# A change to a kernel

A Trainium2 kernel in raw Bass. Each change is traced through the code before it is run; then its result is given, and at the end why.

## The inputs

The reference program's inputs, by name, type and shape:

~~~text
x: float32 [6250, 128]
src: int32 [106250]
dst: int32 [106250]
edge_attr_64: float32 [106250, 64]
edge_weight: float32 [106250]
L0_gnn_We1: float32 [64, 128]
L0_gnn_be1: float32 [128]
L0_gnn_We2: float32 [128, 128]
L0_gnn_be2: float32 [128]
L0_gnn_Wt: float32 [1, 128]
L0_gnn_bt: float32 [128]
L0_gnn_Wn1: float32 [256, 128]
L0_gnn_bn1: float32 [128]
L0_gnn_Wn2: float32 [128, 128]
L0_gnn_bn2: float32 [128]
~~~

## The kernel

This version passes the check below. Parts that the changes do not touch are left out, as marked.

~~~python
from contextlib import ExitStack
import concourse.bass as bass
from concourse import mybir
ALU = mybir.AluOpType
ACT = mybir.ActivationFunctionType
AX_X = mybir.AxisListType.X
F32 = mybir.dt.float32
BF16 = mybir.dt.bfloat16
I32 = mybir.dt.int32
DVE_ENGINE = mybir.EngineType.DVE
PE_ENGINE = mybir.EngineType.PE
ACT_ENGINE = mybir.EngineType.Activation
SP_ENGINE = mybir.EngineType.SP
P = 128
TILES = 4
GE = TILES * P
SG = 4
SE = SG * GE
W = 64
EPS = 1e-5
NEWTON = 3
NEWTON_START = 0x5f375a86
RSTD_STEPS = 3 + 3 * NEWTON
ROOT_BY = 8.0 / 3.0
BT = 4
XCH = 2
RING = 4
PAIR = 2
PE2 = PAIR * GE
EF_LAG, MSG_LAG, H_LAG, SUM_LAG, ADD_LAG, SUPER_LAG = 1, 2, 3, 3, 4, 6
RAW, RAW_BEFORE = 8, 4
ORDER = [0, 2, 1, 3]
# ... lines 33 to 44 stand in the diff
    SUPERS = 1 + E // SE
    G = SUPERS * SG
    SHARED = SUPERS * SE - E
    PAIRS = G // PAIR
    BODY = 4
    SLOTS = PAIR * BODY
    TURNS = SUPERS // 2
    FIRST_TURN = -(-(SPARE.stop + MSG_LAG) // BODY)
    SPAN_TABLES = 4
    SUFFIX_STEPS = next(n for n in range(16) if 1 << n >= SUPERS)
    STEPS = PAIRS + SUPER_LAG - 1
    ROWS = [P, G - P]
    BN = BT * P
    FULL = N // BN
    LAST = N - FULL * BN
    BLOCKS = [(P, BT)] * FULL + [(LAST, 1)]
    CHUNKS = FULL // XCH
    JOBS = BLOCKS + [(P, BT)] * RAW_BEFORE
    ZERO = -(-(N + W) // len(BLOCKS))
    assert C == P and F == 64 and E % SE and SUPERS % 2 == 0 and P < G <= 2 * P
    assert FULL % XCH == 0 and 0 < LAST <= P and 0 < SHARED <= GE
    assert TILES * C == BT * C and BT * C == BN and RAW == 2 * SG == SLOTS and RAW_BEFORE == SG
    table = nc.dram_tensor("node_table", (N, C), F32).ap()
    spans_dram = nc.dram_tensor("spans_dram", (G, 2), I32).ap()
    with ExitStack() as ctx:
        def sb(name, shape, dt=F32):
            return ctx.enter_context(nc.sbuf_tensor(name, shape, dt))
        def psum(name, shape):
            return ctx.enter_context(nc.psum_tensor(name, shape, F32))
        def sem(name):
            return ctx.enter_context(nc.semaphore(name))
        ident = sb("ident", [P, P])
        window_ids = sb("window_ids", [P, W])
        split_ids = sb("split_ids", [P, W1 // IDS, IDS + 1])
        we1 = sb("we1", [P, C])
        we2 = sb("we2", [P, C])
        wn1 = sb("wn1", [P, 2, C])
        wn2 = sb("wn2", [P, C])
        be1_c, be2_c, wt_c, bt_c = (sb(n, [P, 1]) for n in ("be1_c", "be2_c", "wt_c", "bt_c"))
        bn1_all = sb("bn1_all", [P, C])
        bn2_all = sb("bn2_all", [P, C])
        x_sb = sb("x_sb", [P, len(BLOCKS), BT * C])
        staged_own = sb("staged_own", [P, 3, BT * C])
        raw_own = sb("raw_own", [P, RAW - RAW_BEFORE, GE])
        acc = sb("acc", [P, 2, N + W])
        sums, counts = acc[:, 0, :], acc[:, 1, :]
        zero_c = sb("zero_c", [P, 1])
        eps_c, eps_root = sb("eps_c", [P, 1]), sb("eps_root", [P, 1])
        src_rows = sb("src_rows", [P, 2, GE], I32)
        dst_rows = sb("dst_rows", [P, 2, GE], I32)
        span_f = sb("span_f", [P, 2, 2])
        span_i = sb("span_i", [P, 2, 2], I32)
        src_e = sb("src_e", [P, G, TILES], I32)
        raw_e = sb("raw_e", [P, RAW, TILES], I32)
        dst_e = sb("dst_e", [P, G, TILES])
        dst_more = sb("dst_more", [P, TILES])
        spans = sb("spans", [1, G, 2], I32)
        widths = sb("widths", [1, G])
        widest = sb("widest", [1, SUPERS], I32)
        widest_all = sb("widest_all", [1, 1], I32)
        least_from = sb("least_from", [1, 2, 2 * SUPERS])
        lowest = sb("lowest", [1, SUPERS], I32)
        ea = [sb(f"ea{i}", [P, SG, TILES * F]) for i in range(2)]
        ew = [sb(f"ew{i}", [P, SG, GE]) for i in range(2)]
        eaT = sb("eaT", [P, 2, PAIR * 2 * P])
        h1 = sb("h1", [P, 2, PE2])
        tw = sb("tw", [P, 2, PE2])
        efw = sb("efw", [P, 2, PE2])
        gathered = sb("gathered", [P, SLOTS, GE])
        act_fetched = dst_rows[:, 0, 0:2 * C].bitcast(F32).rearrange("p (a c) -> p a c", c=C)
        fetched = sb("fetched", [P, 2, C])
        h = sb("h", [P, SLOTS, GE])
        onehot = sb("onehot", [P, 2, PAIR * TILES, W1])
        onehot_more = sb("onehot_more", [P, TILES, W])
        found = sb("found", [P, BODY, PAIR, 2, W])
        hits_more = sb("hits_more", [P, W])
        ids_f = h[:, 0:4, :].rearrange("p (a b) e -> p a b e", a=2)
        table_sb = ([h1[:, b // 2, b % 2 * GE:(b % 2 + 1) * GE] for b in range(RING)] + [tw[:, 0, 0:GE]]
# ... lines 123 to 130 left out
        psT = psum("psT", [P, PAIR * 2 * P])
# ... lines 132 to 139 left out
        xT_banks = [psT[:, :], psS[:, :]]
        table_banks = [psE[:, 0, :], psE[:, 1, :], psM[:, 0, :], psM[:, 1, :]]
        end_banks = [psT[:, 0:C], psE[:, 1, 0:C], psH[:, 0, 0:C], psH[:, 1, 0:C]]
# ... lines 143 to 171 left out
        eaT_ps, eaT_ready, h1_ps, h1_ready, tw_ready = (
            sem(n) for n in ("eaT_ps", "eaT_ready", "h1_ps", "h1_ready", "tw_ready"))
# ... lines 174 to 211 left out
        def wait(eng, semaphore, value):
            if not (isinstance(value, int) and value <= 0):
                eng.wait_ge(semaphore, value)
        def wait_table(eng):
            for r, n in enumerate((RING, RING, len(BLOCKS) - 2 * RING)):
                eng.wait_ge(table_out[r], 16 * n)
        def live(i, k, lag):
            return not isinstance(i, int) or 0 <= i * BODY + k - lag < PAIRS
        def upto(n):
            return min(n, PAIRS) if isinstance(n, int) else n
        def super_at(i, k):
            return i * 2 + (k - SUPER_LAG) // 2
        def super_live(i, k):
            return k % 2 == 0 and (not isinstance(i, int) or 0 <= super_at(i, k) < SUPERS)
# ... lines 226 to 290 left out
        def numbers_of(engine, p, parts):
            g = p * PAIR + PAIR - 1
            return nc.values_load_multi_w_load_instructions(
                src_rows[g % P:g % P + 1, g // P, :].rearrange("a (j p) -> a j p", j=TILES)
                [:, ORDER[TILES - 1], parts.start:parts.stop], engines=(engine,), min_val=0, max_val=N - 1,
# ... lines 296 to 304 left out
            n = p if p < SPARE.start else p - len(SPARE)
            return gather_in[n % BODY][part], n // BODY * (16 * PART[part])
        def added_for(p):
            if p >= CLOSE_FROM:
                return p - 1
            if p in SPARE:
                return RAW_BEFORE // PAIR + p - SPARE.start + 1
            return max(p - (BODY - 1) - (len(SPARE) if p < SPARE.stop + BODY else 0), 0)
        def by_group(a):
            return [a[E - SE:E].rearrange("(g e) -> g e", e=GE),
                    a[0:(P - SG) * GE].rearrange("(g e) -> g e", e=GE),
                    a[(P - SG) * GE:(G - SG) * GE].rearrange("(g e) -> g e", e=GE)]
        col, row = "(c a) -> c a", "(a c) -> a c"
        loads_first = [(wn1[:, :, :], Wn1.rearrange("(a k) c -> k a c", k=P)),
                       (bn1_all[:, :], bn1.rearrange(row, a=1).to_broadcast([P, C]))]
        loads_act = [(we1[0:F, :], We1), (we1[F:2 * F, :], We1), (be1_c[:, :], be1.rearrange(col, a=1)),
                     (we2[:, :], We2)]
        loads_sp = [(bt_c[:, :], bt.rearrange(col, a=1)), (wt_c[:, :], Wt.rearrange("a c -> c a")),
                    (be2_c[:, :], be2.rearrange(col, a=1))]
        loads_late = [(wn2[:, :], Wn2), (bn2_all[:, :], bn2.rearrange(row, a=1).to_broadcast([P, C]))]
        N_WEIGHTS = len(loads_act) + len(loads_sp)
        @block.sync
        def _(sp):
            def load_x(c):
                sp.dma_start(x_sb[:, c * XCH:(c + 1) * XCH, :],
                             x_blocks[:, c * XCH:(c + 1) * XCH, :]).then_inc(x_in[c], 16)
            def load_rows(tile, a, landed):
                last, first, second = by_group(a)
                for to, of in ((tile[0:SG, 0, :], last), (tile[SG:P, 0, :], first), (tile[0:ROWS[1], 1, :], second)):
                    sp.dma_start(to, of).then_inc(landed, 16)
            def edges_of(n):
                return (E - SE if n < 2 else (n // 2 - 1) * SE) + n % 2 * PE2
            def load_edges(n):
                of = edge_attr[bass.ds(edges_of(n), PE2), :]
                to = ea[n // 2 % 2][:, n % 2 * PAIR:(n % 2 + 1) * PAIR, :]
                if n < RAW // PAIR:
                    sp.dma_start(to, of.rearrange("(g p j) f -> p g (j f)", p=P, j=TILES)).then_inc(ea_in[n % BODY], 16)
                else:
                    sp.dma_start(to.rearrange("p g (j f) -> p (g j) f", j=TILES),
                                 of.rearrange("(t p) f -> p t f", p=P)).then_inc(ea_in[n % BODY], 16)
            def load_weights_of(n):
                sp.dma_start(ew[n // 2 % 2][:, n % 2 * PAIR:(n % 2 + 1) * PAIR, :].rearrange("p g e -> p (g e)"),
                             edge_weight[bass.ds(edges_of(n), PE2)].rearrange("(a e) -> a e", a=1).to_broadcast([P, PE2]))\
                    .then_inc(ew_in[n % BODY], 16)
            def load_raw_e(n, a, b):
                part = src[E - SE:E] if a < SG else src[0:SE]
                sp.dma_start(raw_e[:, a:b, :], part.rearrange("(g p j) -> p g j", p=P, j=TILES)
                             [:, a % SG:(b - 1) % SG + 1, :]).then_inc(raw_e_in[n], 16)
            load_raw_e(0, 0, 2)
            for c in range(CHUNKS):
                load_x(c)
                if c == 1:
                    load_raw_e(1, 2, 4)
                if c == 3:
                    load_raw_e(2, 4, 8)
                    load_rows(src_rows, src, src_in)
            sp.dma_start(x_sb[0:LAST, FULL, 0:C], x_last).then_inc(x_in[CHUNKS], 16)
            load_rows(dst_rows, dst, dst_in)
            for to, of in loads_sp:
                sp.dma_start(to, of).then_inc(weights_in, 16)
            for b, (rows, n) in enumerate(BLOCKS):
                sp.wait_ge(table_ready, b + 1)
                sp.dma_start(table_blocks[:, b, :] if b < FULL else table_last,
                             table_sb[b][0:rows, 0:n * C]).then_inc(table_out[min(b // RING, 2)], 16)
                if b == RING:
                    load_edges(0)
                    load_edges(1)
            load_weights_of(0)
            load_weights_of(1)
            sp.wait_ge(span_ready, 2)
            for r in range(2):
                sp.dma_start(spans_dram[r * P:r * P + ROWS[r], :], span_i[0:ROWS[r], r, :]).then_inc(span_out, 16)
            load_edges(2)
            load_edges(3)
            sp.wait_ge(span_out, 32)
            sp.dma_start(spans[:, :, :], spans_dram.rearrange("(a g) k -> a g k", a=1)).then_inc(spans_in, 16)
            for to, of in loads_late:
                sp.dma_start(to, of).then_inc(late_in, 16)
# ... lines 383 to 396 stand in the diff
                        .then_inc(rows_in[f % 2], 16)
            for n in range(BODY, PAIRS):
                sp.wait_ge(eaT_ps, n - BODY + 1)
                load_edges(n)
                if n == BODY:
                    sp.wait_ge(src_in, 48)
                fetch_rows(n)
                sp.wait_ge(tw_ready, n - BODY + 1)
                load_weights_of(n)
            for n in range(PAIRS, FETCHED[-1] + 4):
                fetch_rows(n)
            sp.wait_ge(last.y_done, 1)
            sp.dma_start(out_last, x_sb[0:LAST, FULL, 0:C]).then_inc(y_out, 16)
        @block.gpsimd
        def _(pool):
            pool.memset(ident[:, :], 0.0).then_inc(ident_ready, 1)
            pool.wait_ge(ident_ready, 1)
            pool.affine_select(out=ident[:, :], in_=ident[:, :], compare_op=ALU.not_equal, fill=1.0,
                               base=0, pattern=[[-1, P]], channel_multiplier=1).then_inc(ident_ready, 1)
            pool.iota(window_ids[:, :], pattern=[[1, W]], base=0, channel_multiplier=0,
                      allow_small_or_imprecise_dtypes=True).then_inc(window_ids_ready, 1)
            pool.iota(split_ids[:, :, :], pattern=[[IDS, W1 // IDS], [1, IDS + 1]], base=0, channel_multiplier=0,
                      allow_small_or_imprecise_dtypes=True).then_inc(window_ids_ready, 1)
            pool.memset(eps_c[:, :], ROOT_BY * ROOT_BY * EPS).then_inc(zero_ready, 1)
            pool.memset(zero_c[:, :], 0.0).then_inc(zero_ready, 1)
            def gather_rows(to, rows, index, landed, by=16):
                pool.indirect_dma_start(to, None, rows, bass.IndirectOffsetOnAxis(index, 0)).then_inc(landed, by)
            for g in range(RAW):
                if g % 2 == 0 and g <= SG:
                    pool.wait_ge(raw_e_in[g // 2], 16)
                for t in range(TILES):
                    gather_rows(raw_rows[g][:, t * C:(t + 1) * C], x, raw_e[:, g, ORDER[t]:ORDER[t] + 1], raw_in[g])
            pool.wait_ge(src_e_ready, 2)
            wait_table(pool)
            for p in range(RAW // PAIR, PAIRS):
                if p >= RAW // PAIR + BODY:
                    pool.wait_ge(pre_ready, added_for(p))
                    pool.nop(nofuse=True)
                for q in range(PAIR):
                    for t in range(TILES):
                        if p in FETCHED + ACT_FETCHED and q * TILES + t == PAIR * TILES - 1:
                            continue
                        if p < PAIRS - 1:
                            landed = landing(p, 0 if q * TILES + t < PART[0] else 1)[0]
                        else:
                            landed = last_gather_in[0 if q == 0 else 1 + t]
                        gather_rows(rows_of(p)[:, q, t * C:(t + 1) * C], table,
                                    src_e[:, p * PAIR + q, t:t + 1], landed,
                                    32 if p in FETCHED + ACT_FETCHED and q * TILES + t == PAIR * TILES - 2 else 16)
        @block.scalar
        def _(act):
            for to, of in loads_first:
                act.dma_start(to, of).then_inc(wn1_in, 16)
            for to, of in loads_act:
                act.dma_start(to, of).then_inc(weights_in, 16)
            act.wait_ge(zero_ready, 2)
            nc.scalar.activation(shift[:, 0:1], zero_c[:, :], ACT.Sigmoid).then_inc(full.y_done, 1)
            def zero_counts(b):
                at = slice(b * ZERO, min(N + W, (b + 1) * ZERO))
                nc.scalar.activation(counts[:, at], zero_c[:, :].to_broadcast([P, at.stop - at.start]), ACT.Copy)\
                    .then_inc(tables_zero, 1)
            for b, (rows, n) in enumerate(JOBS):
                act.wait_ge(xT_ps, b + 1)
                wait(act, table_ps, b - (RING - 1))
                nc.scalar.activation(xT[:, b % RING, 0:n, 0:rows],
                                     xT_banks[b % 2].rearrange("p (t n) -> p t n", t=BT)[:, 0:n, 0:rows],
                                     ACT.Copy).then_inc(xT_ready, 1)
                if b < len(BLOCKS):
                    zero_counts(b)
            act.wait_ge(weights_in, 16 * N_WEIGHTS)
            blocks = count_blocks(act, "act_blocks")
            act_staged = count_blocks(act, "act_staged")
            def copy_sums(g, k):
                act.wait_ge(sum_ps, g + 1)
                nc.scalar.activation(found[:, k % BODY, :, 0, :], pair_sums, ACT.Copy).then_inc(sums_ready, 1)
            def place_rows(p):
                act.wait_ge(pre_ready, p - (BODY - 1))
                to = rows_of(p)[:, PAIR - 1, (TILES - 1) * C:TILES * C]
                if p in FETCHED:
                    f = FETCHED.index(p)
                    act.wait_ge(rows_in[f % 2], (f // 2 + 1) * (16 * P))
                    nc.scalar.activation(to, fetched[:, f % 2, :], ACT.Copy).then_inc(placed, 1)
                else:
                    f = ACT_FETCHED.index(p)
# ... lines 481 to 495 stand in the diff
                        .then_inc(act_rows_in[f % 2], 16)
            def relu(at):
                return nc.scalar.activation(at, at, ACT.Relu)
            def last_step(at):
                copy_sums(PAIRS - 2, PAIRS - 2)
                act.wait_ge(last_pre, 1)
                relu(h[:, at, :]).then_inc(last_h, 1)
                for t in range(TILES):
                    act.wait_ge(last_pre, 2 + t)
                    relu(h[:, at + 1, t * C:(t + 1) * C]).then_inc(last_h, 1)
            def copy_raw(n):
                act.wait_ge(raw_xT_ps, n + 1)
                nc.scalar.activation(raw_xT, raw_bank, ACT.Copy).then_inc(raw_xT_ready, 1)
            def step(i, k):
                s = i * BODY + k
                if s >= PAIRS + 2:
                    if s == PAIRS + 2:
                        last_step((PAIRS - 1) % BODY * PAIR)
                    return
                if live(i, k, ADD_LAG):
                    copy_sums(s - ADD_LAG, k - ADD_LAG)
                if TILE < k <= TILE + BT // 2 and 1 <= i < TURNS:
                    finish_one(act, blocks, low["now"], lambda b: copy_tiles((k - TILE - 1) * 2), False)
                if live(i, k, H_LAG):
                    g = s - H_LAG
                    at = g % BODY * PAIR
                    act.wait_ge(pre_ready, g + 1)
# ... lines 523 to 532 stand in the diff
                if s == 0:
                    act.wait_ge(table_out[0], 16 * RING)
                    relu_h1(s)
                if s == 1:
                    act.wait_ge(table_out[1], 16 * RING)
                if live(i, k, 0):
                    if s < BODY:
                        for n in ([], [0], [1], [2, 3])[s]:
                            weigh(n)
                    else:
                        weigh(s)
                        fetch_rows(s)
                    if 0 < s < BODY:
                        relu_h1(s)
                if s == RAW - RAW_BEFORE - 2:
                    copy_raw(s + 1)
            def weigh(s):
                act.wait_ge(ew_in[s % BODY], s // BODY * 16 + 16)
                wait(act, efw_ready, s - 1)
                of = ew[s // 2 % 2][:, s % 2 * PAIR:(s % 2 + 1) * PAIR, :]
                to = tw[:, s % 2, :]
                if s < RAW // PAIR:
                    to = to.rearrange("c (o q i p) -> c q o i p", o=2, q=PAIR, i=2)
                    of = of.rearrange("c q (p i o) -> c q o i p", i=2, o=2)
                    parts = [(to[:, q, :, :, :], of[:, q, :, :, :]) for q in range(PAIR)]
                else:
                    parts = [(to.rearrange("c (o m p) -> c o m p", o=2, p=P),
                              of.rearrange("c q (i o p) -> c o (q i) p", i=2, o=2))]
                for to, of in parts:
                    made = nc.scalar.activation(to, of, ACT.Sigmoid, bias=bt_c[:, :], scale=wt_c[:, :])
                made.then_inc(tw_ready, 1)
            def relu_h1(s):
                act.wait_ge(h1_ps, s + 1)
                nc.scalar.activation(h1[:, s % 2, :], psH[:, :, :].rearrange("p r e -> p (r e)"), ACT.Relu,
                                     bias=be1_c[:, :]).then_inc(h1_ready, 1)
            def copy_tiles(t):
                nc.scalar.activation(y_rows[:, t:t + 2, :].rearrange("p t c -> p (t c)"), y_ps, ACT.Copy)\
                    .then_inc(y_copied, 1)
            def make_rows(room, b, tiles):
                act.wait_ge(room.shift_ready, b + 1)
                act.nop(nofuse=True)
                for t in tiles:
                    nc.scalar.activation(room.x_at(b, t, 1).rearrange("p a c -> p (a c)"), room.y[:, t, :],
                                         ACT.Identity, bias=shift[:, t:t + 1], scale=rstd[:, t:t + 1])\
                        .then_inc(room.y_done, 1)
            def make_block(b):
                make_rows(full, b, range(BT))
                store_block(b)
            def store_block(b):
                act.wait_ge(full.y_done, b * BT + (BT + full.free))
                act.dma_start(out_blocks[:, bass.ds(b, 1), :], x_sb[:, bass.ds(b, 1), :]).then_inc(y_out, 16)
            def stage(b):
                for to, of in ((staged_counts, counts), (staged_sums, sums)):
                    nc.scalar.activation(to.rearrange("c (t p) -> c t p", t=BT),
                                         of[:, bass.ds(b * BN, BN)].rearrange("c (p t) -> c t p", t=BT), ACT.Copy)\
                        .then_inc(staged, 1)
            def stage_half(b):
                nc.scalar.activation(staged_sums.rearrange("c (t p) -> c t p", t=BT)[:, BT // 2:BT, :],
                                     sums[:, bass.ds(b * BN, BN)].rearrange("c (p t) -> c t p", t=BT)[:, BT // 2:BT, :],
                                     ACT.Copy).then_inc(end_staged, 1)
            def finish(i, k):
                if k == STAGE and 1 <= i <= TURNS:
                    low["before"] = low.get("now")
                if k == STAGE and 1 <= i < TURNS:
                    act.wait_ge(acc_added, (i * BODY - ADD_LAG + 1) * PAIR)
                    low["now"] = lowest_of(ACT_ENGINE, i)
                    finish_one(act, act_staged, low["now"], stage, True)
                if k == ROWS_AT and 2 <= i <= TURNS:
                    finish_one(act, blocks, low["before"], make_block, True)
            low = {}
            straight_line(act, step, finish)
            b = act.snap(blocks, min_val=0, max_val=FULL)
            with act.If(b < FULL):
                b = act.snap(blocks, min_val=0, max_val=FULL - 1)
                nc.scalar.activation(eps_root[:, :], eps_c[:, :], ACT.Sqrt)
                act.wait_ge(acc_added, G)
                stage_half(b)
                act.wait_ge(full.moments_ready, b * BT + BT)
# ... lines 611 to 620 left out
        def _(pe):
            def transpose_ids(a, b):
                rows = ids_f[0:ROWS[b], a, b, :].rearrange("g (j p) -> g j p", j=TILES)
                for q, j in enumerate(ORDER):
                    mm = nc.tensor.transpose(ids_banks[a][b][:, q * P:q * P + ROWS[b]], rows[:, j, :],
                                             ident[0:ROWS[b], 0:ROWS[b]])
                if a == 1 and b == 0:
                    rows = ids_f[0:RAW, a, b, :].rearrange("g (p j) -> g j p", j=TILES)
                    for q, j in enumerate(ORDER):
# ... lines 630 to 672 left out
            def more_windows(m, s, k, wide):
                with pe.If(wide >= W):
                    wait(pe, efw_ready, upto(s - EF_LAG))
                    if isinstance(m, int) and m == SUPERS - 1:
# ... lines 677 to 707 left out
            def step(i, k):
# ... lines 709 to 711 left out
                raw = isinstance(i, int) and i == 0
                if k == TILE and not (isinstance(i, int) and not 1 <= i < TURNS):
# ... lines 714 to 717 left out
                if live(i, k, 0):
                    wait(pe, eaT_ready, s)
                    pe.wait_ge(ea_in[k], i * 16 + 16)
                    for q in range(PAIR):
                        for a in range(2):
                            mm = nc.tensor.transpose(psT[:, (q * 2 + a) * P:(q * 2 + a + 1) * P],
                                                     ea[k // 2][:, k % 2 * PAIR + q, a * P:(a + 1) * P], ident[:, :])
                    mm.then_inc(eaT_ps, 1)
# ... lines 726 to 732 left out
                late_sums = isinstance(i, int) and s in (SUM_LAG, PAIRS + 1)
                if not late_sums:
                    sums_step(i, k, s)
                if live(i, k, MSG_LAG):
                    g = s - MSG_LAG
                    if isinstance(i, int) and g == PAIRS - 1:
                        pe.wait_ge(pre_ready, PAIRS - 1)
                    if raw and k == MSG_LAG:
                        pe.wait_ge(dst_e_ready, 2)
                    pe.wait_ge(efw_ready, g + 1)
                    for q in range(PAIR):
                        for t in range(TILES):
                            at = t // 2 * (PAIR * 2) + q * 2 + t % 2
                            of = slice(at * P, (at + 1) * P)
                            mm = nc.tensor.matmul(psM[:, q, t * P:(t + 1) * P], efw[:, (k - MSG_LAG) % 2, of],
# ... lines 748 to 753 left out
                if live(i, k, 0):
                    follow_gathers(s, 0)
                    pe.wait_ge(eaT_ready, s + 1)
# ... lines 757 to 760 left out
                    for a in range(2):
                        mm = nc.tensor.matmul(psH[:, a, :], we1[a * F:(a + 1) * F, :],
                                              eaT[a * F:(a + 1) * F, k % 2, :], start=True, stop=True)
                    mm.then_inc(h1_ps, 1)
                if raw and k in (0, 2):
                    raw_product(k)
                if live(i, k, EF_LAG):
# ... lines 768 to 780 left out
            def sums_step(i, k, s):
                if live(i, k, SUM_LAG) and not (isinstance(i, int) and s - SUM_LAG == PAIRS - 1):
                    pe.wait_ge(h_ready, s - SUM_LAG + 1)
                if TILE <= k < TILE + BT // 2 and not (isinstance(i, int) and not 1 <= i < TURNS):
                    finish_one(pe, blocks, low["now"], lambda b: node_tiles(b, (k - TILE) * 2), k > TILE)
                if live(i, k, SUM_LAG):
                    g = s - SUM_LAG
                    if isinstance(i, int) and g == PAIRS - 1:
# ... lines 789 to 814 left out
            def follow_gathers(s, part):
                p = s - MSG_LAG
                if isinstance(p, int) and RAW // PAIR <= p < PAIRS - 1:
                    landed, count = landing(p, part)
                    pe.wait_ge(landed, count)
# ... lines 820 to 864 left out
        def _(dve):
# ... lines 866 to 871 left out
            def find_spans(b):
                for n, op in enumerate((ALU.min, ALU.max)):
# ... lines 874 to 945 left out
            def find_hits(to, dst_at):
                tiles = to.shape[1]
                return nc.vector.tensor_tensor(
                    to, window_ids[:, :].rearrange("p (a w) -> p a w", a=1).to_broadcast([P, tiles, W]),
                    dst_at.rearrange("p (t a) -> p t a", a=1).to_broadcast([P, tiles, W]), ALU.is_equal)
# ... lines 951 to 958 left out
            def more_windows(m, s, wide):
                with dve.If(wide >= W):
                    dve.wait_ge(acc_added, upto(s - ADD_LAG) * PAIR)
                    if isinstance(s, int) and s > PAIRS + 1:
                        dve.wait_ge(last_counted, 2 * PAIR)
                    for q in range(SG):
                        lo, hi = span_of(DVE_ENGINE, m * SG + q)
                        with dve.If(hi - lo >= W):
                            dve.reg_add(wide_groups, wide_groups, 1)
                            nc.vector.tensor_scalar(dst_more[:, :], dst_of(m * SG + q), -float(W), None, ALU.add)\
                                .then_inc(more_first, 1)
                            dve.wait_ge(more_first, dve.snap(wide_groups, min_val=1))
                            dve.nop(nofuse=True)
                            with dve.Fori(lo + W, hi + 1, W) as at:
                                dve.reg_add(windows, windows, 1)
                                n = dve.snap(windows, min_val=1)
                                find_hits(onehot_more[:, :, :], dst_more[:, :]).then_inc(more_onehot, 1)
                                dve.wait_ge(more_onehot, n)
                                nc.vector.tensor_scalar(dst_more[:, :], dst_more[:, :], -float(W), None, ALU.add)\
                                    .then_inc(more_moved, 1)
                                add_tiles(hits_more[:, :], onehot_more[:, :, :]).then_inc(more_hits, 1)
                                dve.wait_ge(more_hits, n)
                                add_at(counts, at, hits_more[:, :]).then_inc(more_counted, 1)
                                dve.wait_ge(more_sum, n)
                                add_at(sums, at, psE[:, 0, 0:W]).then_inc(more_added, 1)
                                dve.wait_ge(more_moved, n)
                                dve.wait_ge(more_counted, n)
                                dve.wait_ge(more_added, n)
            ahead = {}
            def make_pre(to, of, rows):
                return nc.vector.tensor_tensor(to, of, rows, ALU.add)
            def hot(g, k, q):
                dst = dst_of(g * PAIR + q)
                for t in range(TILES):
                    made = nc.vector.tensor_scalar(
                        onehot[:, (k - MSG_LAG) % 2, q * TILES + t, :].rearrange("p (a b) -> p a b", b=IDS),
                        split_ids[:, :, 0:IDS], dst[:, t:t + 1], None, ALU.is_equal)
                made.then_inc(onehot_ready, 1)
            def hits(g, k):
                dve.wait_ge(onehot_ready, (g + 1) * PAIR)
                nc.vector.tensor_reduce(
                    found[:, (k - MSG_LAG) % BODY, :, 1, :],
                    onehot[:, (k - MSG_LAG) % 2, :, 0:W].rearrange("p (q t) w -> p q w t", q=PAIR), AX_X, ALU.add)\
                    .then_inc(hits_ready, 1)
            def second_layer(g, k):
                dve.wait_ge(ef_ps, g + 1)
                nc.vector.scalar_tensor_tensor(efw[:, (k - EF_LAG) % 2, :],
                                               psE[:, :, :].rearrange("p r e -> p (r e)"), be2_c[:, :],
                                               tw[:, (k - EF_LAG) % 2, :], ALU.add, ALU.mult)\
                    .then_inc(efw_ready, 1)
            def first_layer(g, k):
                dve.wait_ge(h1_ps, g + 1)
                nc.vector.tensor_scalar(h1[:, k % 2, :], psH[:, :, :].rearrange("p r e -> p (r e)"), be1_c[:, :], 0.0,
                                        ALU.add, ALU.max).then_inc(h1_ready, 1)
            def pre(g, i, k):
                place = (k - MSG_LAG) % BODY
                at = slice(place * PAIR, (place + 1) * PAIR)
                dve.wait_ge(msg_ps, g + 1)
                if isinstance(g, int) and g < RAW // PAIR:
                    rows = raw_pairs[g]
                    if g < RAW_BEFORE // PAIR:
                        dve.wait_ge(table_ready, len(BLOCKS) + (g + 1) * PAIR)
                    else:
                        dve.wait_ge(raw_ready, (g + 1) * PAIR - RAW_BEFORE)
                else:
                    slot = (place - len(SPARE)) % BODY * PAIR
                    rows = rows_of(g) if isinstance(g, int) else gathered[:, slot:slot + PAIR, :]
                    for part in range(2):
                        landed, count = (landing(g, part) if isinstance(g, int)
                                         else (gather_in[slot // PAIR][part], (i - 1) * (16 * PART[part])))
                        dve.wait_ge(landed, count)
                make_pre(h[:, at, :], psM[:, :, :], rows).then_inc(pre_ready, 1)
            def step(i, k):
                s = i * BODY + k
                if isinstance(i, int) and s == RAW - RAW_BEFORE - 1:
                    add_raw_bias(s)
                if checked[DVE_ENGINE] and super_live(i, k):
                    more_windows(super_at(i, k), s, widest_of(DVE_ENGINE, super_at(i, k)))
                    if isinstance(i, int) and super_at(i, k) == SUPERS - 1:
                        stage_first_counts()
# ... lines 1039 to 1044 stand in the diff
                    dve.wait_ge(sums_ready, g + 1)
                    wait(dve, acc_added, g * PAIR)
                    add_found(lows[0], (k - ADD_LAG) % BODY, 0).then_inc(acc_added, 1)
                if live(i, k, MSG_LAG):
                    g = s - MSG_LAG
                    if isinstance(g, int) and g == 0:
                        dve.wait_ge(dst_e_ready, 2)
                    hot(g, k, 0)
                if live(i, k, ADD_LAG):
                    g = s - ADD_LAG
                    dve.wait_ge(acc_added, g * PAIR + 1)
                    add_found(lows[1], (k - ADD_LAG) % BODY, 1).then_inc(acc_added, 1)
                if live(i, k, MSG_LAG):
                    hot(s - MSG_LAG, k, 1)
                    hits(s - MSG_LAG, k)
                if isinstance(i, int) and s == PAIRS:
                    dve.wait_ge(sum_ps, PAIRS - 2)
                    for q in range(PAIR):
                        hot(PAIRS - 1, k + 1, q)
                    hits(PAIRS - 1, k + 1)
                    for n in range(PAIRS - 3, PAIRS):
                        last_lows[n] = least_of(DVE_ENGINE, n * PAIR)
                    second_layer(PAIRS - 1, k)
                    pre(PAIRS - 2, i, k)
                    return
                if isinstance(i, int) and s == 0:
                    for r in range(2):
# ... lines 1072 to 1081 stand in the diff
                    if isinstance(i, int) and s < ADD_LAG:
                        dve.wait_ge(tw_ready, s - EF_LAG + 1)
                    second_layer(s - EF_LAG, k)
                if isinstance(i, int) and s == 1:
                    add_raw_bias(1)
                    find_lowest()
                if k < BODY - 1 and live(i, k + 1, ADD_LAG):
                    ahead[k + 1] = least_of(DVE_ENGINE, (s + 1 - ADD_LAG) * PAIR)
            last_lows = {}
            def last_step(s):
                at = (PAIRS - 1) % BODY * PAIR
                if s == PAIRS + 1:
                    g = s - ADD_LAG
                    dve.wait_ge(sums_ready, g + 1)
                    for q in range(PAIR):
                        dve.wait_ge(acc_added, g * PAIR + q)
                        add_found(last_lows[g][q], g % BODY, q).then_inc(acc_added, 1)
                    dve.wait_ge(hits_ready, PAIRS)
                    for n in range(2 * PAIR):
                        if n == 0:
                            dve.wait_ge(acc_added, (g + 1) * PAIR)
                        else:
                            dve.wait_ge(last_counted, n)
                        g, q = PAIRS - 2 + n // PAIR, n % PAIR
                        add_at(counts, last_lows[g][q], found[:, g % BODY, q, 1, :]).then_inc(last_counted, 1)
                    if not checked[DVE_ENGINE]:
                        stage_first_counts()
                    dve.wait_ge(msg_ps, PAIRS)
                    dve.wait_ge(last_gather_in[0], 16 * TILES)
                    make_pre(h[:, at, :], psM[:, 0, :], rows_of(PAIRS - 1)[:, 0, :]).then_inc(last_pre, 1)
                    for t in range(TILES // 2):
                        pre_tile(at + 1, t)
                if s == PAIRS + 2:
                    dve.wait_ge(sums_ready, PAIRS - 1)
                    for q in range(PAIR):
                        add_sums(PAIRS - 2, q, found[:, (PAIRS - 2) % BODY, q, 0, :])
                    for t in range(TILES // 2, TILES):
                        pre_tile(at + 1, t)
                if s == PAIRS + 3:
                    for q in range(PAIR):
                        dve.wait_ge(sum_ps, PAIRS + q)
                        add_sums(PAIRS - 1, q, last_sums[q])
            def add_sums(g, q, of):
                dve.wait_ge(acc_added, g * PAIR + q)
                add_at(sums, last_lows[g][q], of).then_inc(acc_added, 1)
            def pre_tile(at, t):
                of = slice(t * C, (t + 1) * C)
                dve.wait_ge(last_gather_in[1 + t], 16)
                make_pre(h[:, at, of], psM[:, 1, of], rows_of(PAIRS - 1)[:, 1, of]).then_inc(last_pre, 1)
            def add_raw_bias(n):
                dve.wait_ge(raw_ps, n + 1)
                add_bias(raw_rows[RAW_BEFORE + n], raw_bank).then_inc(raw_ready, 1)
            blocks = count_blocks(dve, "dve_blocks")
            def stage_one(b, to, of):
                nc.vector.tensor_copy(to.rearrange("c (t p) -> c t p", t=BT),
                                      of[:, bass.ds(b * BN, BN)].rearrange("c (p t) -> c t p", t=BT))\
                    .then_inc(staged, 1)
            def stage(b):
                stage_one(b, staged_counts, counts)
                stage_one(b, staged_sums, sums)
            def stage_first_counts():
                b = dve.snap(blocks, min_val=0, max_val=FULL)
                with dve.If(b < FULL):
                    dve.wait_ge(last_counted, 2 * PAIR)
                    dve.nop(nofuse=True)
                    stage_one(dve.snap(blocks, min_val=0, max_val=FULL - 1), staged_counts, counts)
            def make_y(room, b, n, product):
                nc.vector.scalar_tensor_tensor(room.y, room.x_at(b, 0, n), 2.0, product,
                                               ALU.mult, ALU.add).then_inc(room.y_ready, 1)
                dve.wait_ge(room.y_ready, b + 1)
                dve.nop(nofuse=True)
                for t in range(n):
                    nc.vector.bn_stats(room.stats[:, t, :], room.y[:, t, :]).then_inc(room.stats_ready, 1)
            def moments(room, b, n):
                dve.wait_ge(room.stats_ready, b * n + n)
                dve.nop(nofuse=True)
                for t in range(n):
                    nc.vector.bn_aggr(mean_var[0:room.rows, room.at, :][:, t, :], room.stats[:, t, :])\
# ... lines 1160 to 1216 left out
            def finish(i, k):
                if k == SCALE and not (isinstance(i, int) and not 2 <= i <= TURNS):
                    finish_one(dve, blocks, lowest_of(DVE_ENGINE, i - 1), block_scale, True)
                if k == STAGE and not (isinstance(i, int) and not 1 <= i < TURNS):
                    low["now"] = lowest_of(DVE_ENGINE, i)
                if k == Y and not (isinstance(i, int) and not 1 <= i < TURNS):
# ... lines 1223 to 1285 left out
def kernel(**inputs):
# ... lines 1287 to 1292 left out
    for name in _INS:
        a = _np.ascontiguousarray(inputs[name])
        arrays[f"in_{name}"] = a
        args.append(nc.dram_tensor(f"in_{name}", a.shape, _mybir.dt.from_np(a.dtype), kind="ExternalInput").ap())
    shape, dtype = _OUT
    args.append(nc.dram_tensor("out_y", shape, _mybir.dt.from_np(_np.dtype(dtype)), kind="ExternalOutput").ap())
# ... lines 1299 to 1301 left out
~~~

## The check

Each version is built for the chip and then run in the instruction-level simulator with its race detector on. The run must end, and the outputs must be finite and agree with the reference within bounds. A version can fail by a data race, a semaphore race, a deadlock, NaN or inf, wrong values, a read of memory that it has not written, or a refusal by the build. The simulator fills memory that was never written with NaN and refuses most reads of bytes that still belong to an earlier tile. The race detector takes semaphore waits and drains, with what follows from them, as order. Queue order serves between TensorE's matmuls and transposes, except in the row-tile case below; on another engine it does not order a compute instruction's write after an earlier compute instruction's read, whatever the distance. It also counts as data races, when nothing orders them, two engines on one PSUM bank and 32-partition quadrant, reads included; two matmuls from different row tiles of one tiling mode into one bank and quadrant; and two Pool instructions in which different Q7 cores both read or both write the same 16 partitions, the cores being counted from each operand's start partition. A wait on an engine's compute instruction covers its earlier compute instructions. Most reads of SBUF or PSUM bytes last written under another tensor's name are refused, padding included.

## Change 1, to the kernel above

~~~diff
--- before.py
+++ after.py
@@ -33,12 +33,23 @@
 SRC_AT = 7
 W1, IDS = W + 1, 13
 PART = (6, PAIR * TILES - 6)
-CLOSE_FROM = 20
+CLOSE_FROM = 40
 SPARE = range(8, 10)
-FETCH_ROWS, FETCH_STEPS = 16, 8
-FETCHED = list(range(14, 103, FETCH_STEPS))
-ACT_ROWS, ACT_STEPS, ACT_FROM = 12, 11, 6
-ACT_FETCHED = [p + (p in FETCHED) for p in range(ACT_FROM + ACT_STEPS, 102, ACT_STEPS)]
+def row_steps(first, tiles):
+    steps, ends = {}, []
+    for f, rows in enumerate(tiles):
+        for n, count in enumerate(rows):
+            at = sum(rows[:n])
+            steps[first + n] = (f, range(at, at + count))
+        first += len(rows)
+        ends.append(first)
+        assert sum(rows) == P
+    return steps, ends
+EVEN, DENSE = 8 * [16], 3 * [20, 16] + [20]
+FETCH_STEPS, FETCHED = row_steps(10, [EVEN] + 4 * [DENSE, DENSE, EVEN])
+FETCHED = [n + 4 - 8 for n in FETCHED]
+ACT_STEPS, ACT_FETCHED = row_steps(5, [16 * [8]] + 8 * [[16, 12, 16, 12, 16, 12, 16, 12, 16]] + [EVEN])
+ACT_FETCHED = [p + (p in FETCHED) for p in ACT_FETCHED]
 def gnn_kernel(nc, x, src, dst, edge_attr, edge_weight, We1, be1, We2, be2, Wt, bt, Wn1, bn1, Wn2, bn2, out):
     N, C = x.shape
     E, F = edge_attr.shape
@@ -383,14 +394,13 @@
             load_weights_of(2)
             load_weights_of(3)
             def fetch_rows(n):
-                f, at = divmod(n - (FETCHED[0] - FETCH_STEPS + 4), FETCH_STEPS)
-                if not 0 <= f < len(FETCHED) or at * FETCH_ROWS >= P:
+                if n not in FETCH_STEPS:
                     return
-                if f == 0 and at == 0:
+                f, parts = FETCH_STEPS[n]
+                if f == 0 and parts.start == 0:
                     wait_table(sp)
-                if at == 0 and f > 1:
+                if parts.start == 0 and f > 1:
                     sp.wait_ge(placed, f - 1)
-                parts = range(at * FETCH_ROWS, min((at + 1) * FETCH_ROWS, P))
                 rows = numbers_of(SP_ENGINE, FETCHED[f], parts)
                 for part, row in zip(parts, rows):
                     sp.dma_start(fetched[part:part + 1, f % 2, :], table[bass.ds(row, 1), :])\
@@ -481,15 +491,14 @@
                     act.wait_ge(act_rows_in[f % 2], (f // 2 + 1) * (16 * P))
                     nc.scalar.activation(to, act_fetched[:, f % 2, :], ACT.Copy).then_inc(act_placed, 1)
             def fetch_rows(s):
-                f, at = divmod(s - ACT_FROM, ACT_STEPS)
-                if not 0 <= f < len(ACT_FETCHED) or at * ACT_ROWS >= P:
+                if s not in ACT_STEPS:
                     return
-                if f == 0 and at == 0:
+                f, parts = ACT_STEPS[s]
+                if f == 0 and parts.start == 0:
                     act.wait_ge(src_in, 48)
                     wait_table(act)
-                if at == 0 and f > 1:
+                if parts.start == 0 and f > 1:
                     act.wait_ge(act_placed, f - 1)
-                parts = range(at * ACT_ROWS, min((at + 1) * ACT_ROWS, P))
                 rows = numbers_of(ACT_ENGINE, ACT_FETCHED[f], parts)
                 for part, row in zip(parts, rows):
                     act.dma_start(act_fetched[part:part + 1, f % 2, :], table[bass.ds(row, 1), :])\
@@ -523,10 +532,8 @@
                     relu(h[:, at:at + PAIR, :].rearrange("p q e -> p (q e)")).then_inc(h_ready, 1)
                 if s - 1 in FETCHED + ACT_FETCHED:
                     place_rows(s - 1)
-                if live(i, k, 0):
+                if s < BODY:
                     act.wait_ge(eaT_ps, s + 1)
-                    if s > BODY:
-                        act.wait_ge(h1_ps, s - 1)
                     nc.scalar.activation(eaT[:, k % 2, :], psT[:, :], ACT.Copy).then_inc(eaT_ready, 1)
                 if s < RAW - RAW_BEFORE - 1:
                     copy_raw(s)
@@ -1039,6 +1046,9 @@
                 if isinstance(i, int) and s > PAIRS:
                     last_step(s)
                     return
+                if live(i, k, 0) and not (isinstance(i, int) and s < BODY):
+                    dve.wait_ge(eaT_ps, s + 1)
+                    nc.vector.tensor_copy(eaT[:, k % 2, :], psT[:, :]).then_inc(eaT_ready, 1)
                 if live(i, k, ADD_LAG):
                     g = s - ADD_LAG
                     lows = ahead.pop(k) if k in ahead else least_of(DVE_ENGINE, g * PAIR)
@@ -1072,10 +1082,10 @@
                         dve.wait_ge(dst_ps, 1 + r)
                         spread(dst_e, 1, r, dst_e_ready)
                     add_raw_bias(0)
+                if live(i, k, MSG_LAG):
+                    pre(s - MSG_LAG, i, k)
                 if live(i, k, 0) and not (isinstance(i, int) and s < BODY):
                     first_layer(s, k)
-                if live(i, k, MSG_LAG):
-                    pre(s - MSG_LAG, i, k)
                 if isinstance(i, int) and s == 2:
                     add_raw_bias(2)
                 if live(i, k, EF_LAG):
~~~

### Trace

1. Hunks in order.
 - Constants: `CLOSE_FROM` goes 20→40. `row_steps` builds the fetch schedules.
 - SP `fetch_rows`: looks up `FETCH_STEPS`; touches `fetched`, `rows_in`, `placed`.
 - ACT `fetch_rows`: looks up `ACT_STEPS`; touches `act_fetched` (in `dst_rows`), `act_rows_in`, `act_placed`.
 - ACT step: the `psT`→`eaT` copy remains for `s < BODY` only; its `eaT_ps` and `h1_ps` waits go for later steps.
 - DVE step: a new `tensor_copy` `psT`→`eaT[:, k % 2, :]` for s ≥ 4, incrementing `eaT_ready`.
 - DVE step: `pre(s - MSG_LAG)` now precedes `first_layer(s)`.

2. Do the schedules sum and stay distinct? EVEN is 8·16 = 128. DENSE is 3·36+20 = 128 in 7 steps. SP ends are 18, 25, 32, 40, 47, 54, 62, 69, 76, 84, 91, 98, 106, so `FETCHED` = 14, 21, 28, 36, 43, 50, 58, 65, 72, 80, 87, 94, 102. ACT: 16·8 = 128 ends at 21; nine steps of 5·16+4·12 = 128, eight times, end at 30…93; EVEN ends at 101. 21 is in `FETCHED`, so it becomes 22; 30, 39, 48, 57, 66, 75, 84, 93 and 101 do not collide. The last entry 102 equals the old last entry, and the SP tail `range(PAIRS, FETCHED[-1] + 4)` reaches 105, the last step in the dictionary.

3. Are rows issued before they are needed, with no cycle? SP issues the last part for p at n = p+3, behind `tw_ready` ≥ p-1 and `eaT_ps` ≥ p (for p = 102, in the tail, behind lower counts of both). ACT places p at its step p+1, and neither value needs that step. ACT's own fetches finish at step end-1, before placement. Slot reuse: fetch f waits `placed` ≥ f-1, so fetch f-2 in the same slot was copied; ACT does the same with `act_placed`. `rows_in[f % 2]` gets 16·128 per fetch, and the wait is `(f // 2 + 1) * (16 * P)`. Consistent.

4. ACT's first fetch moves from step 6 to 5 and writes bytes of `dst_rows`. In step 5 ACT first waits `pre_ready` ≥ 3, which DVE gives in its step 4, after `spread(dst_e, ...)` at s = 0 and the id work before it. The readers of `dst_rows` themselves are in left-out lines; the printed uses belong to set-up. The tensor name stays `dst_rows`.

5. `CLOSE_FROM` = 40: p = 20..39 now wait `pre_ready` ≥ p-3. Gather p reuses the slot of p-4, whose `pre` raises the count to p-3. For p = 20 the value is 17, and `pre(16)` is the 17th. Could a wait on `gather_in` be met by the wrong increments? `pre(p-4)` waited for both parts' full counts before gather p may start, so a PE wait for p-4 is already satisfied by its own increments. Pairs 14..19 used this distance already. For fetched pairs tile 6 adds 32, so part 1 still totals 32.

6. DVE `eaT` copy, s = 4 (slot 0). It waits `eaT_ps` ≥ 5; PE's step 4 transposes waited `eaT_ready` ≥ 4, so ACT's four increments come before DVE's first: two incrementers, ordered. Is PE's read of slot 0 by h1(2) over, though the `h1_ps` wait left with ACT? DVE step 3 waited `ef_ps` ≥ 3 for `second_layer(2)`, whose matmul needs ACT's `relu_h1(2)`, which waited `h1_ps` ≥ 3. For s = 5, `first_layer(4)` waited `h1_ps` ≥ 5. For a middle s = 50, `first_layer(48)` waited `h1_ps` ≥ 49. That covers every trip. The last, s = PAIRS-1, is the same.

7. `psT` bank: PE overwrites it after `wait(pe, eaT_ready, s)`, now raised by DVE after its read. ACT's last read in step 3 precedes through count 4. Operands are [128, 512] F32, PSUM to SBUF, legal on VectorE.

8. What did `eaT_ready` from ACT order besides `eaT`? First, `tw`: `second_layer(s-1)` waits `tw_ready` only for s < 4. Formerly `ef_ps` implied PE had seen ACT's `eaT_ready` s+1, after `weigh(s-1)`. That chain is gone. But at DVE step s ≥ 4, `dve.wait_ge(sums_ready, g + 1)` with g = s-4 needs ACT's `copy_sums(s-4)`, the first work of ACT step s, after `weigh(s-1)` in step s-1. At s = 50: `sums_ready` ≥ 47, ACT step 50, after `weigh(49)`. At s = PAIRS the same wait stands before `second_layer`.

9. Second, placed rows: `pre(p)` at DVE step p+2 has no wait on `placed`. Placement is in ACT step p+1. The same `sums_ready` ≥ p-1 comes from ACT step p+2 and precedes `pre` in DVE's stream. For p = 21: `sums_ready` ≥ 20 from ACT step 23, placement in step 22. For p = 102, DVE step 104 does its ADD wait before `pre`. Ordered.

10. Other ACT writes: `tw` has its own `efw_ready` ≥ s-1. `found` slot of pair g is rewritten in ACT step g+4; ACT's `weigh(g+3)` waited `efw_ready` ≥ g+2, DVE step g+2, after `add_found(g-4)` in step g. No gap.

11. `pre`/`first_layer` swap. For g < PAIRS-1, PE's MSG(g) into `psM` waits `efw_ready` g+1, which covers `pre(g-1)`: both sit in DVE step g+1, and `pre` still precedes `second_layer`; MSG(PAIRS-1) has its own `pre_ready` wait. PE emits MSG(s-2) before h1(s), so waiting `msg_ps` first follows PE's order. `psH`: h1(s) before `first_layer(s-1)` is done? The old ACT signal never covered that for s > 4, so the left-out lines 757-760 had to; the new DVE signal adds to it.

12. Cycle test at a middle step: DVE step s opens with `eaT_ps` ≥ s+1, needing PE step s-1 complete: `h_ready` s-3 from `pre(s-4)` (DVE step s-2), `efw_ready` s-2 (DVE s-2), `eaT_ready` s (DVE s-1, its first copy), `h1_ready` s-1 (DVE s-2). ACT step s-1 needs `efw_ready` s-2 and `pre_ready` s-3. All are behind DVE. At s = 4 the same holds with ACT's copies. `more_windows` on DVE precedes the copy, and PE's matching block waits `efw_ready` ≥ s-1, DVE step s-1. Left-out lines 709-711 decide its place.

13. Register use: SP loads 20 row numbers at once instead of 16, ACT 16 instead of 12. The Trainium skill does not say how many registers a sequencer offers; no printed line shows a limit.

14. Weighing: no race or cycle follows from printed lines. The riskiest access is DVE's read of `tw` and of placed rows after ACT's `eaT_ready` is gone; `dve.wait_ge(sums_ready, g + 1)` closes both. The remaining doubt is the larger register batches and the unseen set-up readers of `dst_rows`. The forecast is a pass.

Verdict before the run: it passes the check (chance of passing: 82 in 100).

### Result

The version passed the check.

## Why change 1 passed

A near version failed with a semaphore race:

~~~text
SemaphoreRace: DVE (I-42566) waits for semaphore $157 last_gather_in3 >= 16, which can be met part-way through Pool (I-14909) (incremented it to 32): on hardware the wait may pass before all of it has landed.
~~~

From that version to this one:

~~~diff
--- before.py
+++ after.py
@@ -49,5 +49,5 @@
 FETCH_STEPS, FETCHED = row_steps(10, [EVEN] + 4 * [DENSE, DENSE, EVEN])
 FETCHED = [n + 4 - 8 for n in FETCHED]
-ACT_STEPS, ACT_FETCHED = row_steps(5, [16 * [8]] + 9 * [[16, 12, 16, 12, 16, 12, 16, 12, 16]])
+ACT_STEPS, ACT_FETCHED = row_steps(5, [16 * [8]] + 8 * [[16, 12, 16, 12, 16, 12, 16, 12, 16]] + [EVEN])
 ACT_FETCHED = [p + (p in FETCHED) for p in ACT_FETCHED]
 def gnn_kernel(nc, x, src, dst, edge_attr, edge_weight, We1, be1, We2, be2, Wt, bt, Wn1, bn1, Wn2, bn2, out):
~~~

The easiest place to break was the last entry of `ACT_FETCHED`. For a fetched pair, Pool skips the eighth gather and raises the semaphore by 32 on the seventh. That fits pairs counted by `landing`, where part 1 totals 16·2 = 32. The last pair, `PAIRS - 1`, instead has one semaphore per late tile, and `pre_tile` waits `last_gather_in[1 + t]` for 16.

The near version's `9 * [...]` ends at 21 + 81 = 102. Since 102 is in `FETCHED`, `p + (p in FETCHED)` makes it 103. The message shows Pool raising `last_gather_in3` to 32 against DVE's `>= 16`. That is q = 1, t = 2 of the last pair, so 103 is `PAIRS - 1`. The wait can pass half-way through one DMA's increments. This rule comes from the message, and the Trainium skill's page on DMA agrees that only the full increment means the data landed.

Here `8 * [...] + [EVEN]` gives ends up to 93, then 101, which is not in `FETCHED`. The highest fetched pair is 102 from `FETCHED`, the same highest as before the change, so no fetched pair reaches the last-pair branch.

The moved `eaT` copy holds because `dve.wait_ge(sums_ready, g + 1)` still places DVE after ACT's earlier `weigh` and `place_rows`.

On a chip. No chip run of this version is shown, and a pass in the simulator leaves that open.

The trace in hindsight. The forecast was right. Steps 6, 8 and 9 decided it: earlier h1 reads are finished before `eaT` is overwritten, and `sums_ready` orders `tw` and the placed rows. One sentence of step 11 is false: the old ACT signal did cover `psH` for s > 4. Before its `eaT` copy in step s ACT waited `pre_ready` ≥ s-2, which DVE raised by `pre(s-3)` in its step s-1, and in the old order that stood after `first_layer(s-1)`. So the left-out lines 757-760 need not have held that order. The conclusion survives, because DVE's own copy in step s follows `first_layer(s-1)` and raises the `eaT_ready` that PE waits for before h1(s). Step 2 checked ACT entries only against `FETCHED`, and step 5's total of 32 was not tested against the last pair, where each late tile has its own semaphore; that is the near version's fault and the trace never named it. Step 8's account of the former `ef_ps` chain and part of step 12 rest on left-out lines. The pass settles the checker's view of the larger register batches and of the earlier write into `dst_rows`.

To carry over. When a schedule that selects loop trips is regenerated, compute its last entries after every adjustment, and test them against trips that use different semaphores or increments, such as a separately handled last pair.
